# Hand-synchronised raw-Bass kernel for conditional projection, top-8 routing and bias mix, pipelined three batches deep over five engines

A Trainium2 kernel in raw Bass, reviewed for correctness before it was run.

## The reference

~~~python
import numpy as np
import jax
import jax.numpy as jnp
def _softmax(x, axis=-1):
    return jax.nn.softmax(x, axis=axis)
def _gelu(x):
    return jax.nn.gelu(x, approximate=True)
def _silu(x):
    return jax.nn.silu(x)
def _sigmoid(x):
    return jax.nn.sigmoid(x)
def _layernorm(x, axis=-1, eps=1e-05):
    m = jnp.mean(x, axis=axis, keepdims=True)
    v = jnp.var(x, axis=axis, keepdims=True)
    return (x - m) / jnp.sqrt(v + eps)
def _scatter_add(tgt, idx, src, axis=0):
    return tgt.at[idx].add(src)
def _segment_sum(src, seg, n):
    return jax.ops.segment_sum(src, seg, n)
kernel_name = 'mk_adaln_ffn_d1_seqx_r2_8be9c0'
def setup_inputs(seed: int=0):
    np.random.seed(seed)
    _w = jnp.asarray
    def _rec_inputs():
        import jax
        import jax.numpy as jnp
        _rk = jax.random.key(seed)
        x = -7.109e-05 + 0.9999 * jax.random.normal(jax.random.fold_in(_rk, 1), (64, 128, 2048), jnp.float32)
        _lenS = 128 - jax.random.randint(jax.random.fold_in(_rk, 7), (64,), 0, max(1, 128 // 4) + 1, jnp.int32)
        _lenS2 = 128 - jax.random.randint(jax.random.fold_in(_rk, 8), (64,), 0, max(1, 128 // 4) + 1, jnp.int32)
        itok_B_0_15 = jax.random.randint(jax.random.fold_in(_rk, 11), (64,), 0, 16, jnp.int32)
        return (x, itok_B_0_15)
    x, itok_B_0_15 = _rec_inputs()
    def _L0_cond_setup():
        import jax, jax.numpy as jnp
        import numpy as np
        B, C, T = (64, 128, 2048)
        S, D = (16, 128)
        key = jax.random.key(seed)
        k1, k2, k3 = jax.random.split(key, 3)
        x = jax.random.normal(k1, (B, C, T), dtype=jnp.float32)
        condition = jax.random.randint(k2, (B,), 0, S, dtype=jnp.int64)
        bound = float(np.sqrt(6.0 / C))
        weights = jax.random.uniform(k3, (S, C, D), dtype=jnp.float32, minval=-bound, maxval=bound)
        return {'x': x, 'condition': condition, 'weights': weights}
    _L0_cond_all = _L0_cond_setup()
    _L0_cond_in = {k: v for k, v in _L0_cond_all.items() if k in ('weights',)}
    del _L0_cond_all
    def _L0_ffn_setup():
        import jax, jax.numpy as jnp
        import numpy as np
        K_TOP = 8
        key = jax.random.key(seed)
        k1, k2, k3 = jax.random.split(key, 3)
        B, S, H, E = (4, 2048, 2048, 64)
        hidden_states = jax.random.normal(k1, (B, S, H), dtype=jnp.float32)
        router_weight = jax.random.normal(k2, (E, H), dtype=jnp.float32)
        router_bias = jnp.zeros((E,), dtype=jnp.float32)
        expert_bias = jax.random.normal(k3, (E, H), dtype=jnp.float32) * 0.1
        return {'hidden_states': hidden_states, 'router_weight': router_weight, 'router_bias': router_bias, 'expert_bias': expert_bias}
    _L0_ffn_all = _L0_ffn_setup()
    _L0_ffn_in = {k: v for k, v in _L0_ffn_all.items() if k in ('router_weight', 'router_bias', 'expert_bias')}
    del _L0_ffn_all
    return {'x': x, 'itok_B_0_15': itok_B_0_15, 'L0_cond_weights': _L0_cond_in['weights'], 'L0_ffn_router_weight': _L0_ffn_in['router_weight'], 'L0_ffn_router_bias': _L0_ffn_in['router_bias'], 'L0_ffn_expert_bias': _L0_ffn_in['expert_bias']}
def reference(x, itok_B_0_15, L0_cond_weights, L0_ffn_router_weight, L0_ffn_router_bias, L0_ffn_expert_bias):
    import jax
    import jax.numpy as jnp
    def _L0_cond_ref(x, condition, weights):
        import jax, jax.numpy as jnp
        import numpy as np
        B, C, T = (64, 128, 2048)
        S, D = (16, 128)
        W = weights[condition]
        return jnp.einsum('bct,bcd->bdt', x, W)
    def _L0_ffn_ref(hidden_states, router_weight, router_bias, expert_bias):
        import jax, jax.numpy as jnp
        import numpy as np
        K_TOP = 8
        B, S, H = hidden_states.shape
        E = router_weight.shape[0]
        T = B * S
        flat = hidden_states.reshape(T, H)
        logits = jnp.einsum('th,eh->te', flat, router_weight) + router_bias
        scores = jax.nn.softmax(logits, axis=-1)
        topk_w, topk_idx = jax.lax.top_k(scores, K_TOP)
        w_sum = topk_w.sum(axis=-1, keepdims=True)
        w_dense = jnp.zeros((T, E), dtype=scores.dtype).at[jnp.arange(T)[:, None], topk_idx].add(topk_w)
        bias_mix = jnp.einsum('te,eh->th', w_dense, expert_bias)
        out = flat * w_sum + bias_mix
        return out.reshape(B, S, H)
    x = x + _L0_ffn_ref(_L0_cond_ref(x, itok_B_0_15, L0_cond_weights), L0_ffn_router_weight, L0_ffn_router_bias, L0_ffn_expert_bias)
    return x
_drawn_inputs = setup_inputs
def setup_inputs(seed=0):
    import zlib
    import numpy as np
    out = dict(_drawn_inputs(seed))
    spreads = {'L0_ffn_router_bias': (0.0, 0.1)}
    factors = {}
    for name, (base, spread) in spreads.items():
        noise = np.random.default_rng([zlib.crc32(name.encode()), seed]).standard_normal(out[name].shape)
        drawn = base * np.exp(spread * noise) if base else spread * noise
        out[name] = jnp.asarray(drawn.astype(out[name].dtype))
    for name, factor in factors.items():
        out[name] = (out[name] * factor).astype(out[name].dtype)
    return out
~~~

## The kernel

A first version; none has passed the check yet.

The kernel computes `out = x + w_sum * (W[cond].T x + mix)` for 64 batches. Routing logits are reassociated as `W.T (x @ router.T)`, so the router product does not wait for the projection. Most large products are split into `F32R` high and low parts to keep near-fp32 accuracy at the fast matmul rate. Transposing batch b, routing batch b-1 and projecting batch b-2 overlap in one step, with a four-step prologue, a fifteen-trip loop unrolled by four and two drain steps, all ordered by explicit semaphores.

~~~python
from contextlib import ExitStack
import concourse.bass as bass
from concourse import mybir
F32 = mybir.dt.float32
F32R = mybir.dt.float32r
I32 = mybir.dt.int32
ALU = mybir.AluOpType
ACT = mybir.ActivationFunctionType
AX = mybir.AxisListType
P = 128
PIECE = 512
LOWEST = -3.0e38
XRING = 4
UNROLL = 4
def adaln_router(nc, x, condition, weights, router_weight, router_bias, expert_bias, out):
    B, C, T = x.shape
    S, _, D = weights.shape
    E = router_weight.shape[0]
    PIECES = T // PIECE
    BLOCKS = PIECE // P
    TB = T // P
    HALF = T // 2
    PH = PIECES // 2
    LOOPS = B // UNROLL - 1
    assert C == P and D == P and E == 64 and B % UNROLL == 0 and PIECES == 4
    with ExitStack() as ctx:
        def sb(name, shape, dt=F32):
            return ctx.enter_context(nc.sbuf_tensor(name, shape, dt))
        def bank(name):
            return ctx.enter_context(nc.psum_tensor(name, [P, PIECE], F32))
        def sem(name):
            return ctx.enter_context(nc.semaphore(name))
        ident = sb("ident", [P, P])
        cond_sb = sb("cond_sb", [1, B], I32)
        bias_sb = sb("bias_sb", [P, E])
        router_sb = sb("router_sb", [E, T])
        router_hl = sb("router_hl", [P, TB, 2, E], F32R)
        expert_sb = sb("expert_sb", [P, T])
        expert_hl = sb("expert_hl", [P, T], F32R)
        w_all = sb("w_all", [P, S, D])
        w_all_hl = sb("w_all_hl", [P, 2, S, D], F32R)
        x_sb = sb("x_sb", [P, XRING, T])
        x_hi = sb("x_hi", [P, 2, T], F32R)
        x_lo = sb("x_lo", [P, 2, T], F32R)
        out_sb = sb("out_sb", [P, 2, T])
        w_sb = sb("w_sb", [P, 4, D])
        w_hl = sb("w_hl", [P, 4, 2, D], F32R)
        z_sb = sb("z_sb", [P, 2, E])
        kept_t_hi = sb("kept_t_hi", [P, 2, P], F32R)
        kept_t_lo = sb("kept_t_lo", [P, 2, P], F32R)
        w_sum = sb("w_sum", [P, 2, 1])
        xt_hi = sb("xt_hi", [P, 4, PIECE], F32R)
        xt_lo = sb("xt_lo", [P, 4, PIECE], F32R)
        logits = sb("logits", [P, E])
        rest = sb("rest", [P, E])
        top8 = sb("top8", [P, 8])
        neg_max = sb("neg_max", [P, 1])
        e_all = sb("e_all", [P, E])
        e_rest = sb("e_rest", [P, E])
        e_kept = sb("e_kept", [P, E])
        sums = sb("sums", [P, 2])
        inv_sums = sb("inv_sums", [P, 2])
        kept_twice = sb("kept_twice", [P, 2, E])
        xt_ps = [bank(f"xt_ps{i}") for i in range(2)]
        p_ps = [bank(f"p_ps{i}") for i in range(2)]
        z_ps = [bank(f"z_ps{i}") for i in range(2)]
        logits_ps = bank("logits_ps")
        kept_t_ps = bank("kept_t_ps")
        x_loaded = [sem(f"x_loaded{i}") for i in range(XRING)]
        out_stored = [sem(f"out_stored{i}") for i in range(2)]
        router_loaded = sem("router_loaded")
        w_loaded = sem("w_loaded")
        expert_loaded = sem("expert_loaded")
        bias_loaded = sem("bias_loaded")
        cond_loaded = sem("cond_loaded")
        ident_zero = sem("ident_zero")
        ident_ready = sem("ident_ready")
        router_in_ps = sem("router_in_ps")
        router_hi_ready = sem("router_hi_ready")
        router_ready = sem("router_ready")
        expert_hi_ready = sem("expert_hi_ready")
        expert_ready = sem("expert_ready")
        w_all_hi_ready = sem("w_all_hi_ready")
        w_all_ready = sem("w_all_ready")
        xt_in_ps = sem("xt_in_ps")
        xt_hi_ready = sem("xt_hi_ready")
        xt_lo_ready = sem("xt_lo_ready")
        routed = sem("routed")
        p_ready = sem("p_ready")
        finished = sem("finished")
        x_hi_ready = sem("x_hi_ready")
        x_lo_ready = sem("x_lo_ready")
        w_ready = sem("w_ready")
        z_ready = sem("z_ready")
        logits_in_ps = sem("logits_in_ps")
        logits_ready = sem("logits_ready")
        top8_ready = sem("top8_ready")
        rest_ready = sem("rest_ready")
        neg_max_ready = sem("neg_max_ready")
        exp_ready = sem("exp_ready")
        e_kept_ready = sem("e_kept_ready")
        inv_ready = sem("inv_ready")
        kept_ready = sem("kept_ready")
        w_sum_ready = sem("w_sum_ready")
        kept_t_in_ps = sem("kept_t_in_ps")
        kept_t_hi_ready = sem("kept_t_hi_ready")
        kept_t_ready = sem("kept_t_ready")
        def is_loop(m):
            return not isinstance(m, int)
        def wait(eng, s, value):
            if is_loop(value) or value > 0:
                eng.wait_ge(s, value)
        def steps(eng, step):
            for j in range(-UNROLL, 0):
                i = UNROLL + j
                step(0, j, True, i >= 1, i >= 2)
            with eng.Fori(0, LOOPS) as m:
                for j in range(UNROLL):
                    step(m, j, True, True, True)
            step(LOOPS, 0, False, True, True)
            step(LOOPS, 1, False, False, True)
        block = ctx.enter_context(nc.Block())
        @block.sync
        def _(sp):
            def load(m, o):
                wait(sp, finished, PIECES * (4 * m + o - XRING + 1))
                sp.dma_start(x_sb[:, o % XRING, :],
                             x[4 * m + o, :, :]).then_inc(x_loaded[o % XRING], 16)
            sp.dma_start(router_sb[:, :], router_weight).then_inc(router_loaded, 16)
            load(0, 0)
            sp.dma_start(cond_sb[:, :], condition).then_inc(cond_loaded, 16)
            sp.dma_start(w_all[:, :, :], weights.rearrange("s c d -> c s d")).then_inc(w_loaded, 16)
            load(0, 1)
            sp.dma_start(bias_sb[:, :], router_bias.to_broadcast([P, E])).then_inc(bias_loaded, 16)
            for r in range(2):
                sp.dma_start(expert_sb[r * E:(r + 1) * E, :], expert_bias).then_inc(expert_loaded, 16)
            load(0, 2)
            def store(m, o):
                for h in range(2):
                    sp.wait_ge(finished, PIECES * (4 * m + o) + PH * (h + 1))
                    sp.dma_start(out[4 * m + o, :, h * HALF:(h + 1) * HALF],
                                 out_sb[:, o % 2, h * HALF:(h + 1) * HALF]).then_inc(out_stored[o % 2], 16)
            load(0, 3)
            store(0, 0)
            with sp.Fori(0, LOOPS) as m:
                for i in range(UNROLL, 2 * UNROLL):
                    load(m, i)
                    store(m, i - 3)
            for o in range(1, UNROLL):
                store(LOOPS, o)
            for s in out_stored:
                sp.wait_ge(s, 16 * 2 * B // 2)
        @block.tensor
        def _(pe):
            def transposes(m, o, n):
                if n == 0:
                    pe.wait_ge(x_loaded[o % XRING], 16 * (m + o // XRING + 1))
                k = PIECES * (4 * m + o) + n
                wait(pe, xt_lo_ready, k - 1)
                for q in range(BLOCKS):
                    c0 = n * PIECE + q * P
                    last = pe.transpose(xt_ps[n % 2][:, q * P:(q + 1) * P],
                                        x_sb[:, o % XRING, c0:c0 + P], ident[:, :])
                last.then_inc(xt_in_ps, 1)
            def route(m, o, n):
                k = PIECES * (4 * m + o) + n
                if n == 0:
                    wait(pe, z_ready, 4 * m + o - 1)
                pe.wait_ge(xt_lo_ready, k + 1)
                z = z_ps[o % 2]
                for q in range(BLOCKS):
                    t = n * BLOCKS + q
                    pe.matmul(z[:, 0:2 * E], xt_hi[:, n, q * P:(q + 1) * P],
                              router_hl[:, t, :, :].rearrange("p a e -> p (a e)"),
                              start=(t == 0), stop=False)
                    last = pe.matmul(z[:, 0:E], xt_lo[:, n, q * P:(q + 1) * P],
                                     router_hl[:, t, 0, :], start=False, stop=(t == TB - 1))
                last.then_inc(routed, 1)
            def project(m, o, n):
                b = 4 * m + o
                if n % PH == 0:
                    pe.wait_ge(x_lo_ready, 2 * b + n // PH + 1)
                wait(pe, finished, PIECES * b + n - 1)
                acc = p_ps[n % 2][:, :]
                cols = slice(n * PIECE, (n + 1) * PIECE)
                pe.matmul(acc, w_hl[:, o % 4, 0, :], x_hi[:, o % 2, cols], start=True, stop=False)
                pe.matmul(acc, w_hl[:, o % 4, 0, :], x_lo[:, o % 2, cols], start=False, stop=False)
                pe.matmul(acc, w_hl[:, o % 4, 1, :], x_hi[:, o % 2, cols], start=False, stop=False)
                if n == 0:
                    pe.wait_ge(kept_t_ready, b + 1)
                pe.matmul(acc, kept_t_hi[:, o % 2, :], expert_hl[:, cols], start=False, stop=False)
                pe.matmul(acc, kept_t_lo[:, o % 2, :], expert_hl[:, cols],
                          start=False, stop=True).then_inc(p_ready, 1)
            def score(m, o):
                b = 4 * m + o
                pe.wait_ge(w_ready, 2 * (b + 1))
                wait(pe, logits_ready, b)
                pe.wait_ge(z_ready, b + 1)
                pe.matmul(logits_ps[:, 0:E], w_sb[:, o % 4, :], z_sb[:, o % 2, :],
                          start=True, stop=True).then_inc(logits_in_ps, 1)
            def turn_kept(m, o):
                b = 4 * m + o
                wait(pe, kept_t_ready, b)
                pe.wait_ge(kept_ready, b + 1)
                pe.transpose(kept_t_ps[:, 0:P], kept_twice[:, :, :].rearrange("p a e -> p (a e)"),
                             ident[:, :]).then_inc(kept_t_in_ps, 1)
            pe.wait_ge(ident_ready, 1)
            pe.wait_ge(router_loaded, 16)
            for t in range(TB):
                r = t % (TB // 2)
                last = pe.transpose(p_ps[t // (TB // 2)][:, r * E:(r + 1) * E],
                                    router_sb[:, t * P:(t + 1) * P], ident[0:E, 0:E])
            last.then_inc(router_in_ps, 1)
            def step(m, j, new, mid, old):
                i = UNROLL + j
                first = i == 0
                for n in range(PIECES):
                    if new:
                        transposes(m, i, n)
                    if mid and n == 1:
                        score(m, i - 1)
                    if old:
                        if i == 2 and n == 0:
                            pe.wait_ge(expert_ready, 1)
                        project(m, i - 2, n)
                    if mid and n == 3:
                        turn_kept(m, i - 1)
                    if n == 0 and mid:
                        route(m, i - 1, PIECES - 1)
                    if n > 0 and new:
                        if first and n == 1:
                            pe.wait_ge(router_ready, 2)
                        route(m, i, n - 1)
            steps(pe, step)
        @block.scalar
        def _(act):
            def xt_high(m, o, n):
                k = PIECES * (4 * m + o) + n
                act.wait_ge(xt_in_ps, k + 1)
                wait(act, routed, k - 3)
                act.copy(xt_hi[:, n, :], xt_ps[n % 2][:, :]).then_inc(xt_hi_ready, 1)
            def x_high(m, o, h):
                b = 4 * m + o
                act.wait_ge(x_loaded[o % XRING], 16 * (m + o // XRING + 1))
                wait(act, p_ready, PIECES * (b - 1))
                cols = slice(h * HALF, (h + 1) * HALF)
                act.copy(x_hi[:, o % 2, cols], x_sb[:, o % XRING, cols]).then_inc(x_hi_ready, 1)
            def exponentials(m, o):
                b = 4 * m + o
                wait(act, inv_ready, b)
                act.wait_ge(neg_max_ready, b + 1)
                act.activation(e_all[:, :], logits[:, :], ACT.Exp, bias=neg_max[:, 0:1],
                               accum_out=sums[:, 1:2]).then_inc(exp_ready, 1)
                act.wait_ge(rest_ready, b + 1)
                act.activation(e_rest[:, :], rest[:, :], ACT.Exp,
                               bias=neg_max[:, 0:1]).then_inc(exp_ready, 1)
            def kept_high(m, o):
                b = 4 * m + o
                wait(act, p_ready, PIECES * (b - 1))
                act.wait_ge(kept_t_in_ps, b + 1)
                act.copy(kept_t_hi[:, o % 2, :], kept_t_ps[:, 0:P]).then_inc(kept_t_hi_ready, 1)
            act.wait_ge(router_in_ps, 1)
            for g in range(2):
                act.copy(router_hl[:, g * TB // 2:(g + 1) * TB // 2, 0, :],
                         p_ps[g][:, :].rearrange("p (t e) -> p t e", e=E)).then_inc(router_hi_ready, 1)
            def split_constants():
                act.wait_ge(w_loaded, 16)
                act.copy(w_all_hl[:, 0, :, :], w_all[:, :, :]).then_inc(w_all_hi_ready, 1)
                act.wait_ge(expert_loaded, 32)
                act.copy(expert_hl[:, :], expert_sb[:, :]).then_inc(expert_hi_ready, 1)
            def step(m, j, new, mid, old):
                i = UNROLL + j
                for n in range(PIECES):
                    if new:
                        xt_high(m, i, n)
                    if mid and n < 2:
                        x_high(m, i - 1, n)
                    if mid and n == 2:
                        exponentials(m, i - 1)
                    if mid and n == 3:
                        kept_high(m, i - 1)
                if i == 0:
                    split_constants()
            steps(act, step)
        @block.vector
        def _(dve):
            def xt_low(m, o, n):
                k = PIECES * (4 * m + o) + n
                dve.wait_ge(xt_hi_ready, k + 1)
                dve.tensor_tensor(xt_lo[:, n, :], xt_ps[n % 2][:, :], xt_hi[:, n, :].bitcast(F32),
                                  ALU.subtract).then_inc(xt_lo_ready, 1)
            def z_sum(m, o):
                b = 4 * m + o
                dve.wait_ge(routed, PIECES * (b + 1))
                dve.tensor_reduce(z_sb[:, o % 2, :],
                                  z_ps[o % 2][:, 0:2 * E].rearrange("p (a e) -> p e a", a=2),
                                  AX.X, ALU.add).then_inc(z_ready, 1)
            def add_bias(m, o):
                b = 4 * m + o
                dve.wait_ge(logits_in_ps, b + 1)
                wait(dve, exp_ready, 2 * b)
                dve.tensor_tensor(logits[:, :], logits_ps[:, 0:E], bias_sb[:, :],
                                  ALU.add).then_inc(logits_ready, 1)
            def top(m, o):
                b = 4 * m + o
                dve.max(top8[:, :], logits[:, :]).then_inc(top8_ready, 1)
                dve.wait_ge(top8_ready, b + 1)
                dve.tensor_scalar(neg_max[:, :], top8[:, 0:1], -1.0, None,
                                  ALU.mult).then_inc(neg_max_ready, 1)
                dve.match_replace(rest[:, :], top8[:, :], logits[:, :], LOWEST).then_inc(rest_ready, 1)
            def keep(m, o):
                b = 4 * m + o
                dve.wait_ge(exp_ready, 2 * (b + 1))
                dve.scalar_tensor_tensor(e_kept[:, :], e_all[:, :], 1.0, e_rest[:, :], ALU.mult, ALU.subtract,
                                         accum_out=sums[:, 0:1]).then_inc(e_kept_ready, 1)
                dve.wait_ge(e_kept_ready, b + 1)
                dve.reciprocal(inv_sums[:, :], sums[:, :]).then_inc(inv_ready, 1)
                wait(dve, kept_t_in_ps, b)
                dve.wait_ge(inv_ready, b + 1)
                dve.tensor_scalar(kept_twice[:, :, :], e_kept[:, :].unsqueeze(1).to_broadcast([P, 2, E]),
                                  inv_sums[:, 0:1], None, ALU.mult).then_inc(kept_ready, 1)
                wait(dve, finished, PIECES * (b - 1))
                dve.tensor_tensor(w_sum[:, o % 2, :], sums[:, 0:1], inv_sums[:, 1:2],
                                  ALU.mult).then_inc(w_sum_ready, 1)
            def kept_low(m, o):
                dve.wait_ge(kept_t_hi_ready, 4 * m + o + 1)
                dve.tensor_tensor(kept_t_lo[:, o % 2, :], kept_t_ps[:, 0:P],
                                  kept_t_hi[:, o % 2, :].bitcast(F32), ALU.subtract).then_inc(kept_t_ready, 1)
            def finish(m, o, n):
                b = 4 * m + o
                cols = slice(n * PIECE, (n + 1) * PIECE)
                if n == 0:
                    dve.wait_ge(w_sum_ready, b + 1)
                    wait(dve, out_stored[o % 2], 32 * (2 * m + o // 2))
                dve.wait_ge(p_ready, PIECES * b + n + 1)
                dve.scalar_tensor_tensor(out_sb[:, o % 2, cols], p_ps[n % 2][:, :], w_sum[:, o % 2, :],
                                         x_sb[:, o % XRING, cols], ALU.mult, ALU.add).then_inc(finished, 1)
            for g in range(2):
                dve.wait_ge(router_hi_ready, g + 1)
                dve.tensor_tensor(router_hl[:, g * TB // 2:(g + 1) * TB // 2, 1, :],
                                  p_ps[g][:, :].rearrange("p (t e) -> p t e", e=E),
                                  router_hl[:, g * TB // 2:(g + 1) * TB // 2, 0, :].bitcast(F32),
                                  ALU.subtract).then_inc(router_ready, 1)
            def split_constants():
                dve.wait_ge(w_all_hi_ready, 1)
                dve.tensor_tensor(w_all_hl[:, 1, :, :], w_all[:, :, :],
                                  w_all_hl[:, 0, :, :].bitcast(F32), ALU.subtract).then_inc(w_all_ready, 1)
                dve.wait_ge(expert_hi_ready, 1)
                dve.tensor_tensor(expert_hl[E:2 * E, :], expert_sb[E:2 * E, :],
                                  expert_hl[E:2 * E, :].bitcast(F32), ALU.subtract).then_inc(expert_ready, 1)
                dve.wait_ge(bias_loaded, 16)
            def step(m, j, new, mid, old):
                i = UNROLL + j
                for n in range(PIECES):
                    if mid and n == 1:
                        z_sum(m, i - 1)
                    if new:
                        xt_low(m, i, n)
                    if mid and n == 1:
                        add_bias(m, i - 1)
                        dve.wait_ge(logits_ready, 4 * m + i)
                    if mid and n == 2:
                        keep(m, i - 1)
                    if old:
                        finish(m, i - 2, n)
                    if mid and n == 1:
                        top(m, i - 1)
                    if mid and n == 3:
                        kept_low(m, i - 1)
                if i == 0:
                    split_constants()
            steps(dve, step)
        @block.gpsimd
        def _(pool):
            pool.memset(ident[:, :], 0.0).then_inc(ident_zero, 1)
            pool.wait_ge(ident_zero, 1)
            pool.affine_select(out=ident[:, :], in_=ident[:, :], compare_op=ALU.not_equal, fill=1.0, base=0,
                               pattern=[[-1, P]], channel_multiplier=1).then_inc(ident_ready, 1)
            pool.wait_ge(cond_loaded, 16)
            pool.wait_ge(w_all_ready, 1)
            def pick_weights(m, o):
                b = 4 * m + o
                wait(pool, p_ready, PIECES * (b - 3))
                s = pool.value_load(cond_sb[0:1, bass.ds(b, 1)], min_val=0, max_val=S - 1)
                pool.tensor_copy(w_sb[:, o % 4, :],
                                 w_all[:, bass.ds(s, 1), :].rearrange("p a d -> p (a d)")).then_inc(w_ready, 1)
                pool.tensor_copy(w_hl[:, o % 4, :, :],
                                 w_all_hl[:, :, bass.ds(s, 1), :].rearrange("p h a d -> p h (a d)")
                                 .bitcast(F32)).then_inc(w_ready, 1)
            def x_low(m, o, h):
                b = 4 * m + o
                cols = slice(h * HALF, (h + 1) * HALF)
                pool.wait_ge(x_hi_ready, 2 * b + h + 1)
                pool.tensor_tensor(x_lo[:, o % 2, cols], x_sb[:, o % XRING, cols],
                                   x_hi[:, o % 2, cols].bitcast(F32), ALU.subtract).then_inc(x_lo_ready, 1)
            def step(m, j, new, mid, old):
                i = UNROLL + j
                if new:
                    pick_weights(m, i)
                if mid:
                    for h in range(2):
                        x_low(m, i - 1, h)
            steps(pool, step)
_INS = ["x", "itok_B_0_15", "L0_cond_weights", "L0_ffn_router_weight", "L0_ffn_router_bias", "L0_ffn_expert_bias"]
def kernel(**inputs):
    import numpy as np
    import concourse.bacc as bacc
    from concourse.bass_utils import run_bass_kernel_spmd
    nc = bacc.Bacc("TRN2", target_bir_lowering=False, num_devices=1)
    arrays, aps = {}, []
    for name in _INS:
        a = np.ascontiguousarray(inputs[name])
        if a.ndim == 1:
            a = a.reshape(1, -1)
        arrays[name] = a
        aps.append(nc.dram_tensor(name, a.shape, mybir.dt.from_np(a.dtype), kind="ExternalInput").ap())
    shape = inputs["x"].shape
    aps.append(nc.dram_tensor("out", shape, F32, kind="ExternalOutput").ap())
    adaln_router(nc, *aps)
    r = run_bass_kernel_spmd(nc, [arrays], core_ids=[0])
    return r.results[0]["out"]
~~~

## The check

The check is the build for the chip, then a run in the instruction-level simulator with its race detector on. The run must end, and the outputs must be finite and agree with the reference within bounds. The ways it can end:

A. it passes
B. a data race: two accesses to the same memory (SBUF, PSUM or DRAM) that nothing orders, a PSUM bank conflict among them
C. a semaphore race: a wait that different increments can meet, or an increment or clear that is not ordered with a wait and can change what the wait sees
D. deadlock or hang: instructions wait on each other for ever, whether the build finds the cycle, the simulator stops, or the run times out
E. NaN or inf turns up in an output or on the way
F. wrong values: finite, but they differ from the reference by more than the check allows
G. a read of memory that was never written or still holds another tile's data, or an access out of bounds
H. the build refuses the kernel: no space, an operand or instruction that the hardware rules do not allow, or a check of the builder such as low-precision accumulation
I. the chip stops the program with an error

## The review, before the run

**Trip cover.** `LOOPS` is 15. The prologue handles new batches 0–3 and the loop handles `4*m+i`, i = 4..7, which is 4..63. The drain runs mid 63 and old 62, then old 63. SP stores batch 0, then 1..60 in the loop, then 61..63. Each `out_stored` semaphore gets 32 batches × 32 = 1024, which equals `16 * 2 * B // 2`.

**Space.** SBUF comes to about 163 KiB per partition. PSUM uses exactly eight one-bank tensors. There are 43 semaphores.

**x_sb ring.** `load` waits for `finished >= 4*(b-3)`, which means all four pieces of b-4. That chains back through `p_ready`, `x_lo_ready` and `x_hi_ready` to every reader, and the PE transposes come earlier in PE order. At most one load is in flight per `x_loaded` semaphore.

**xt_ps, xt_hi, xt_lo.** The transpose of piece k waits for `xt_lo_ready >= k-1`, so both readers of k-2 are done. ACT waits for `routed >= k-3`, so route k-4 has released the slot. DVE inherits that through `xt_hi_ready`. ACT and DVE never read the same bank together.

**z_ps, z_sb.** `route` at n=0 waits for `z_ready >= b-1`, so z_sum(b-2) is done. z_sum(b) overwrites the z_sb slot of b-2 after `logits_in_ps` for b-2 was waited on.

**p_ps.** `finished >= 4b+n-1` releases the bank used two pieces earlier. Its first use, for the router transposes, is closed by `router_ready >= 2`.

**logits_ps, kept_t_ps.** Each has one writer, which waits for the last reader (`logits_ready`, `kept_t_ready`). ACT reads kept_t_ps before DVE does.

**x_hi, x_lo, kept_t.** ACT waits for `p_ready >= 4*(b-1)`, so project(b-2) is done. The Pool and DVE writes follow ACT's semaphore.

**w_sb, w_hl.** Four slots; `p_ready >= 4*(b-3)` frees b-4.

**Softmax scratch.** `wait(dve, exp_ready, 2 * b)` protects logits, rest and neg_max. `wait(act, inv_ready, b)` protects e_all, e_rest and sums column 1. The w_sum product reads only sums column 0 and inv_sums column 1, so ACT's next accumulation does not touch its inputs. DVE read-after-write pairs carry their own waits (`top8_ready`, `e_kept_ready`, `inv_ready`, `w_sum_ready`, `logits_ready`).

**out_sb.** finish(b) waits for `32 * (2*m + o//2)`, which is 32·floor(b/2). Two store DMAs share the semaphore, but only full totals are awaited. `expert_loaded` is likewise awaited only at 32.

**Deadlock.** In step b PE issues transposes(b,1) before score(b-1). DVE does z_sum(b-1) first, needing only route(b-1,3), which PE issued at n=0. keep(b-1) needs ACT's exponentials, which follow xt_high(b,2). PE's transposes(b,2) needs only `xt_lo_ready >= 4b+1`. turn_kept(b-1) at n=3 follows keep. Pool's start waits for `w_all_ready`, raised at the end of step 0; nothing in step 0 needs Pool beyond `ident`. No cycle was found.

**Algebra.** out = w_sum·(h + kept/Σkept · expert) + x, which matches the reference. The 128-row transpose of `kept_twice` meets expert high in rows 0–63 and expert low in rows 64–127. `z_sum` adds the high and low router halves. `LOWEST` plus the bias stays finite and its exponential is 0, so e_all − e_rest is e_all for kept experts; for dropped experts it is exactly zero. Logits have a spread near 64, so swaps at rank 8 carry negligible weight.

**Operands.** DVE takes one PSUM input at a time, GpSimd takes none, and SBUF input pairs start on equal partitions. Operands of the F32R matmuls are written as `F32R`.

**Least trusted.** In `route`, only the narrow matmul on `z[:, 0:E]` carries `stop`; columns E:2E never see one. PSUM's accumulation bits do not depend on it: the Trainium skill's PSUM page says the closing flag has no observable effect. A builder or simulator group check keyed by columns could still object. Next come the loop-dependent wait values, which need many registers, and the `accum_out` of `scalar_tensor_tensor` with `ALU.subtract`, which must sum the result.

Chances: A 0.63, B 0.07, C 0.05, D 0.05, E 0.01, F 0.07, G 0.03, H 0.08, I 0.01.

Forecast: A.

## The result

The version passed the check.

## Why

Nothing shown isolates a single line, and no earlier try is printed. The pass covers the whole version; the reasons below come from the code.

**Transposed x (`xt_ps`, `xt_hi`, `xt_lo`).** Piece k takes one of two banks. PE waits with `wait(pe, xt_lo_ready, k - 1)`, so DVE, the last reader of piece k-2, is done. ACT reads the bank first, and DVE follows after `dve.wait_ge(xt_hi_ready, k + 1)`, so the two never read the bank at once. The SBUF copies have four slots, and `wait(act, routed, k - 3)` means route k-4 has finished. Route k-2, which PE issues before transposes k, already waits for the same `xt_lo_ready` count, so this wait restates an order that PE's program has.

**The z accumulation.** Both matmuls of a block share one bank. Only the wide one starts, with `start=(t == 0)`, and it is issued first. The narrow one has `start=False`, so it adds to columns 0:E and leaves the rest alone. A start on the narrow matmul would clear the bits of the whole bank. By the accumulate rule, the next wide matmul would then overwrite the first block's low half in columns E:2E (not run). The missing `stop` there did not stop the build or the run.

**x ring and stores.** `load` waits for `PIECES * (4 * m + o - XRING + 1)`, which is 4(b-3): all pieces of batch b-4. `finished` follows `p_ready`, which follows PE's earlier transposes and the reads by ACT and Pool. `finish` waits for `32 * (2 * m + o // 2)`, the full total of all earlier stores from that `out_sb` slot. Two half stores share the semaphore, so a wait for one half's 16 could be met by increments from both (not run).

**Softmax chain.** `wait(dve, exp_ready, 2 * b)` holds the rewriting of `logits`, and so of `neg_max` and `rest`, until both exponentials of batch b-1 are done. `wait(act, inv_ready, b)` holds `e_all`, `e_rest` and `sums[:, 1:2]`. The later `w_sum` product uses `sums[:, 0:1]` and `inv_sums[:, 1:2]`, and ACT writes neither. The columns are not the sole guard: `finish(b, 0)` waits for `w_sum_ready` before DVE raises the `neg_max_ready` of batch b+1, which ACT's next accumulation needs.

**Step order.** In step b, PE issues `route` of (b-1, piece 3) at n=0. DVE's `z_sum(b-1)` comes at n=1, and PE's `score(b-1)` at n=1 waits for it. `keep` follows ACT's exponentials, which need `xt_high(b,2)` and so PE's transposes of (b, 2). Their own wait asks for `xt_lo_ready` of 4b+1, already given at n=0. The run ended, so no wait closed a cycle.

**Constants.** DVE waits for `bias_loaded` at the end of step 0, before the first `add_bias` in step 1. PE takes `expert_ready` before its first `project`, and Pool starts after `w_all_ready`, which step 0 raises without Pool's help beyond `ident`.

**Numerics.** Dropped experts give identical exponentials in `e_all` and `e_rest`, so the difference is exactly zero. The products keep high·high and both cross terms. The score matmul is plain fp32.

The evidence does not give the error margin, nor does it show which split terms the check needs.

## On a chip

The simulator pass leaves the chip's own numerics open: the Trainium skill's ScalarE page gives `exp` a budget of 400 ULP, and nothing shown says how the chip rounds `F32R`. No run on a chip is shown, so timing and the real overlap of the five engines are open too.

## The review in hindsight

The forecast was right. What decided it was tracing most rotating buffers back to their last reader with numbers, and then walking step b in PE, ACT and DVE order rather than trusting the pipeline's look. The review closed ACT's next accumulation against `w_sum` by naming the exact columns; it did not note that the wait on `w_sum_ready` in `finish` orders the two as well.

Its least trusted place, the unmatched `stop` on columns E:2E, turned out to be harmless. The doubt was fair, and the review separated it from the hardware effect.

Two real gaps are these. It did not trace `bias_loaded` or `expert_ready` to their first uses, though the lines are short and hold. Its numerics paragraph never mentioned that the low·low products are dropped in the projection and the routing, so its argument on values left that loss out.

## What to carry to other kernels

In a hand-synchronised pipeline, write each wait as "this count means batch or piece X is done", and check that X is the last user of the slot about to be overwritten, on every engine that touches it. When several DMAs share a semaphore, wait only for the full total of the DMAs on it that the wait is to cover, and check that no later DMA on it can be in flight before those have landed. When matmuls of different widths accumulate together in one PSUM bank and the same quadrants, the first one issued covers the columns of all the others, as here, and a start flag is used, it belongs on that first one alone, because a start clears the bits of the whole bank in the quadrants it writes.
